# Deeper buffering for the item pipeline in the set-up phase, and a reordering of row-maximum work around the query chain in the tile loop

A Trainium2 kernel in raw Bass, reviewed for correctness before it was run.

## The reference

~~~python
import numpy as np
import jax
import jax.numpy as jnp
def _softmax(x, axis=-1):
    return jax.nn.softmax(x, axis=axis)
def _gelu(x):
    return jax.nn.gelu(x, approximate=True)
def _silu(x):
    return jax.nn.silu(x)
def _sigmoid(x):
    return jax.nn.sigmoid(x)
def _layernorm(x, axis=-1, eps=1e-05):
    m = jnp.mean(x, axis=axis, keepdims=True)
    v = jnp.var(x, axis=axis, keepdims=True)
    return (x - m) / jnp.sqrt(v + eps)
def _scatter_add(tgt, idx, src, axis=0):
    return tgt.at[idx].add(src)
def _segment_sum(src, seg, n):
    return jax.ops.segment_sum(src, seg, n)
kernel_name = 'mk_adj_seq_d1_adj_r2_d3fe24'
def setup_inputs(seed: int=0):
    np.random.seed(seed)
    _w = jnp.asarray
    def _rec_inputs():
        import jax
        import jax.numpy as jnp
        _gk = jax.random.key(seed)
        x = -0.000929 + 1 * jax.random.normal(jax.random.fold_in(_gk, 1), (4096, 128), jnp.float32)
        _a = jax.random.bernoulli(jax.random.fold_in(_gk, 2), 0.00390625, (4096, 4096))
        _a = jnp.logical_or(_a, jnp.swapaxes(_a, -1, -2))
        _a = jnp.logical_or(_a, jnp.eye(4096, dtype=bool))
        adj = _a.astype(jnp.int32)
        return (x, adj)
    x, adj = _rec_inputs()
    def _L0_gnn_setup():
        import jax, jax.numpy as jnp
        import numpy as np
        DIM = 128
        HEADS = 8
        DIM_FF = 512
        N = 2048
        HEAD_DIM = DIM // HEADS
        SCALE = HEAD_DIM ** (-0.5)
        def layer_norm(x, gamma, beta, eps=1e-05):
            mu = jnp.mean(x, axis=-1, keepdims=True)
            var = jnp.var(x, axis=-1, keepdims=True)
            return (x - mu) * jax.lax.rsqrt(var + eps) * gamma + beta
        key = jax.random.key(seed)
        ks = jax.random.split(key, 8)
        x = jax.random.normal(ks[0], (N, DIM), dtype=jnp.float32)
        adj = jax.random.randint(ks[1], (N, N), 0, 2, dtype=jnp.int32)
        adj = adj.at[jnp.arange(N), jnp.arange(N)].set(1)
        s = 1.0 / np.sqrt(DIM)
        w_qkv = jax.random.normal(ks[2], (DIM, 3 * DIM), dtype=jnp.float32) * s
        w_proj = jax.random.normal(ks[3], (DIM, DIM), dtype=jnp.float32) * s
        b_proj = jnp.zeros((DIM,), jnp.float32)
        w1 = jax.random.normal(ks[4], (DIM, DIM_FF), dtype=jnp.float32) * s
        b1 = jnp.zeros((DIM_FF,), jnp.float32)
        w2 = jax.random.normal(ks[5], (DIM_FF, DIM), dtype=jnp.float32) / np.sqrt(DIM_FF)
        b2 = jnp.zeros((DIM,), jnp.float32)
        g1 = jnp.ones((DIM,), jnp.float32)
        be1 = jnp.zeros((DIM,), jnp.float32)
        g2 = jnp.ones((DIM,), jnp.float32)
        be2 = jnp.zeros((DIM,), jnp.float32)
        return {'x': x, 'adj': adj, 'w_qkv': w_qkv, 'w_proj': w_proj, 'b_proj': b_proj, 'w1': w1, 'b1': b1, 'w2': w2, 'b2': b2, 'g1': g1, 'be1': be1, 'g2': g2, 'be2': be2}
    _L0_gnn_all = _L0_gnn_setup()
    _L0_gnn_in = {k: v for k, v in _L0_gnn_all.items() if k in ('w_qkv', 'w_proj', 'b_proj', 'w1', 'b1', 'w2', 'b2', 'g1', 'be1', 'g2', 'be2')}
    del _L0_gnn_all
    return {'x': x, 'adj': adj, 'L0_gnn_w_qkv': _L0_gnn_in['w_qkv'], 'L0_gnn_w_proj': _L0_gnn_in['w_proj'], 'L0_gnn_b_proj': _L0_gnn_in['b_proj'], 'L0_gnn_w1': _L0_gnn_in['w1'], 'L0_gnn_b1': _L0_gnn_in['b1'], 'L0_gnn_w2': _L0_gnn_in['w2'], 'L0_gnn_b2': _L0_gnn_in['b2'], 'L0_gnn_g1': _L0_gnn_in['g1'], 'L0_gnn_be1': _L0_gnn_in['be1'], 'L0_gnn_g2': _L0_gnn_in['g2'], 'L0_gnn_be2': _L0_gnn_in['be2']}
def reference(x, adj, L0_gnn_w_qkv, L0_gnn_w_proj, L0_gnn_b_proj, L0_gnn_w1, L0_gnn_b1, L0_gnn_w2, L0_gnn_b2, L0_gnn_g1, L0_gnn_be1, L0_gnn_g2, L0_gnn_be2):
    import jax
    import jax.numpy as jnp
    def _L0_gnn_ref(x, adj, w_qkv, w_proj, b_proj, w1, b1, w2, b2, g1, be1, g2, be2):
        import jax, jax.numpy as jnp
        import numpy as np
        DIM = 128
        HEADS = 8
        DIM_FF = 512
        N = 2048
        HEAD_DIM = DIM // HEADS
        SCALE = HEAD_DIM ** (-0.5)
        def layer_norm(x, gamma, beta, eps=1e-05):
            mu = jnp.mean(x, axis=-1, keepdims=True)
            var = jnp.var(x, axis=-1, keepdims=True)
            return (x - mu) * jax.lax.rsqrt(var + eps) * gamma + beta
        n = x.shape[0]
        qkv = layer_norm(x, g1, be1) @ w_qkv
        qkv = qkv.reshape(n, 3, HEADS, HEAD_DIM)
        q, k, v = (qkv[:, 0], qkv[:, 1], qkv[:, 2])
        scores = jnp.einsum('nhd,mhd->hnm', q, k) * SCALE
        mask = (adj != 0)[None, :, :]
        scores = jnp.where(mask, scores, -jnp.inf)
        attn = jax.nn.softmax(scores, axis=-1)
        out = jnp.einsum('hnm,mhd->nhd', attn, v).reshape(n, DIM)
        x = x + out @ w_proj + b_proj
        h2 = layer_norm(x, g2, be2)
        ff = jax.nn.gelu(h2 @ w1 + b1) @ w2 + b2
        return x + ff
    x = _L0_gnn_ref(x, adj, L0_gnn_w_qkv, L0_gnn_w_proj, L0_gnn_b_proj, L0_gnn_w1, L0_gnn_b1, L0_gnn_w2, L0_gnn_b2, L0_gnn_g1, L0_gnn_be1, L0_gnn_g2, L0_gnn_be2)
    return x
_drawn_inputs = setup_inputs
def setup_inputs(seed=0):
    import zlib
    import numpy as np
    out = dict(_drawn_inputs(seed))
    spreads = {'L0_gnn_b_proj': (0.0, 0.1),
     'L0_gnn_b1': (0.0, 0.1),
     'L0_gnn_b2': (0.0, 0.1),
     'L0_gnn_g1': (1.0, 0.2),
     'L0_gnn_be1': (0.0, 0.1),
     'L0_gnn_g2': (1.0, 0.2),
     'L0_gnn_be2': (0.0, 0.1)}
    factors = {}
    for name, (base, spread) in spreads.items():
        noise = np.random.default_rng([zlib.crc32(name.encode()), seed]).standard_normal(out[name].shape)
        drawn = base * np.exp(spread * noise) if base else spread * noise
        out[name] = jnp.asarray(drawn.astype(out[name].dtype))
    for name, factor in factors.items():
        out[name] = (out[name] * factor).astype(out[name].dtype)
    return out
~~~

## The kernel before

This version passed the check below.

Parts that the change does not touch are left out, as marked.

~~~python
import numpy as np
import concourse.bass as bass
from concourse import mybir
from contextlib import ExitStack
F32 = mybir.dt.float32
BF16 = mybir.dt.bfloat16
FP8 = mybir.dt.float8e4
I32 = mybir.dt.int32
ALU = mybir.AluOpType
ACT = mybir.ActivationFunctionType
AX = mybir.AxisListType
N, DIM, HEADS, DIM_FF = 4096, 128, 8, 512
HD = DIM // HEADS
SCALE = HD ** -0.5
EPS = 1e-5
BIG = 2.0 ** 100
TILE = 512
TILES = N // TILE
SUB = TILE // 128
SUBS = N // 128
MB = N // 128
CHUNKS = N // 512
Q_PART = [0, 0, 1, 1, 0, 2]
K_PART = [0, 1, 0, 1, 2, 0]
STACK = HD * len(Q_PART)
KROWS = STACK + 3
PAIR = 2
HG = 2
GROUPS = HG * MB
EXPS = GROUPS * 2
ROWS = SUB * HEADS * CHUNKS
SPLIT_OPS = 5
LAG = 2
SLOTS = 7
FC = DIM_FF // 128
ROW_START, ROW_END = 4, 59
POOL_MASK = (7, 11, 15, 19, 23)
ROW_LESS = {**{g: 4 for g in range(4, 11)}, **{g: 3 for m in POOL_MASK for g in (m, m + MB)}, 11: 0, 13: 1, 38: 0}
ADJ_W = 1024
ADJ_C = N // ADJ_W
FILL_B = {1 + h: ("q", h) for h in range(HEADS)}
for _j, _steps in enumerate([(9, 13, 16, 17), (22, 26, 27, 29), (30, 31, 34, 36), (40, 41, 44, 45)]):
    FILL_B.update({g: ("mask", _j, f) for f, g in enumerate(_steps)})
for _j, _steps in enumerate([(33, 35), (38, 42), (52, 53), (61, 62)]):
    FILL_B.update({g: ("shift", _j, half) for half, g in enumerate(_steps)})
FILL_C = {37: ("sum", 0)}
FILL_D = {10: ("sum", 1), 12: ("proj",), 18: ("h2t",), 20: ("up", 0), 21: ("up", 1), 24: ("up", 2), 25: ("up", 3),
          32: ("down",)}
CONVERT = {}
for _j, _steps in enumerate([(0, 1, 2, 3), (21, 22, 25, 26), (33, 34, 35, 36), (47, 49, 50, 53)]):
    CONVERT.update({g: (_j + 1, f) for f, g in enumerate(_steps)})
SPLIT = {21: 0, 33: 1, 47: 2, 59: 3}
assert len({**FILL_B, **FILL_C, **FILL_D}) == len(FILL_B) + len(FILL_C) + len(FILL_D)
NB, ND = len(FILL_B), len(FILL_C) + len(FILL_D)
SQRT_STEP = 14
GELU_STEP = 28
STORE_STEP = 36
SEEN_STEP = 50
ITEMS = HEADS * (1 + CHUNKS)
ROW_LAG = 4
FIRST_STEPS = ITEMS + ROW_LAG
FIRST_FILLS = ADJ_C * SUB
FIRST_MASKS = {18 + 3 * n: n for n in range(FIRST_FILLS)}
DVE_MASKS = {3: 2, 5: 3}
POOL_FIRST_MASKS = {10 + 4 * k: 4 + k for k in range(FIRST_FILLS - 4)}
POOL_NEXT_MASKS = {60: 0, 64: 1, 68: 2}
POOL_ONES = {11 + 8 * h: h for h in range(HEADS)}
def first_rows(st):
    n = st - ROW_LAG
    return (n % HEADS, n // HEADS - 1) if n >= HEADS else (None, None)
def fills_before(i):
    if isinstance(i, int):
        if i == 0:
            return FIRST_FILLS
        return FIRST_FILLS + NB * min(i, TILES - 1) + len(FILL_C) * i + len(FILL_D) * (i - 1)
    return i * (NB + ND) + (FIRST_FILLS - len(FILL_D))
def fill_plan(b, c, d):
    steps = {**(FILL_B if b else {}), **(FILL_C if c else {}), **(FILL_D if d else {})}
    return {g: (n, steps[g]) for n, g in enumerate(sorted(steps))}
def pool_masked(m):
    return m in POOL_MASK
POOL_PAIRS = {}
for _g in range(GROUPS):
    if pool_masked(_g % MB):
        for _q in range(2):
            POOL_PAIRS[_g, _q] = len(POOL_PAIRS)
NP = len(POOL_PAIRS)
OTHER_PAIRS = {}
for _g in range(GROUPS):
    if not pool_masked(_g % MB):
        for _q in range(2):
            OTHER_PAIRS[_g, _q] = len(OTHER_PAIRS)
NO = len(OTHER_PAIRS)
assert not pool_masked(MB - 1) and not pool_masked(0)
def row_units(g):
    free = [k for k in range(ROW_START, ROW_END) if k not in ROW_LESS]
    spread = ROWS - sum(ROW_LESS.values())
    first = sum(n for k, n in ROW_LESS.items() if k < g) + spread * sum(k < g for k in free) // len(free)
    if g in ROW_LESS:
        return list(range(first, first + ROW_LESS[g]))
    if g not in free:
        return []
    return list(range(first, first + spread * (free.index(g) + 1) // len(free) - spread * free.index(g) // len(free)))
TURNS_OF_6 = next(n for n in range(0, EXPS, 6) if (EXPS - n) % 7 == 0)
PLACE = [n % 6 if n < TURNS_OF_6 else (n - TURNS_OF_6) % 7 for n in range(EXPS)]
# ... lines 106 to 119 left out
def program(nc, x, adj, w_qkv, w_proj, b_proj, w1, b1, w2, b2, g1, be1, g2, be2, const, out):
    with ExitStack() as ctx:
        def sb(name, shape, dt):
            return ctx.enter_context(nc.sbuf_tensor(name, shape, dt))
        def sem(name):
            return ctx.enter_context(nc.semaphore(name))
        xnT_dram = nc.dram_tensor("xnT_dram", (TILES, DIM, TILE), F32, kind="Internal").ap()
        k_stack = sb("k_stack", [KROWS, HEADS, N], BF16)
        q_stack = [sb(f"q_stack{p}", [KROWS, HEADS, TILE], BF16) for p in range(2)]
        v_ones = sb("v_ones", [128, MB, HEADS, HD + 1], F32)
        probs = sb("probs", [128, SLOTS, PAIR * TILE], F32)
        mask_t = [sb(f"mask_t{p}", [128, MB, TILE], FP8) for p in range(2)]
        adj_in = sb("adj_in", [128, 2, ADJ_W], I32)
        row_mask = sb("row_mask", [128, 2, N], BF16)
# ... lines 134 to 145 left out
        b1_col = sb("b1_col", [128, FC], F32)
        xq = sb("xq", [DIM, TILE], F32)
        q_hi = sb("q_hi", [STACK, TILE], BF16)
        q_rest = sb("q_rest", [STACK, TILE], F32)
        q_mid = sb("q_mid", [STACK, TILE], BF16)
        masked_out = sb("masked_out", [128, 2, 512], BF16)
        row_max = sb("row_max", [128, SUB, HEADS, CHUNKS], F32)
        neg_max = sb("neg_max", [128, SUB, HEADS], F32)
        max_part = sb("max_part", [128, SUB, HEADS, 3], BF16)
        max_rest = sb("max_rest", [128, SUB, HEADS], F32)
        attn = sb("attn", [128, HG, TILE], F32)
        recip = sb("recip", [128, TILE], F32)
        x_res = sb("x_res", [128, SUB, DIM], F32)
        rows2 = sb("rows2", [128, SUB, DIM], F32)
        h2T = sb("h2T", [128, TILE], F32)
        hidden = sb("hidden", [128, FC, TILE], F32)
        stats = sb("stats", [128, SUB, 6], F32)
        mean_var = sb("mean_var", [128, SUB, 2], F32)
        inv_var = sb("inv_var", [128, SUB], F32)
        rstd = sb("rstd", [128, SUB], F32)
        x_all = probs[:, 0:4, :].rearrange("p a b -> p (a b)").rearrange("p (t d) -> p t d", d=DIM)
        wk_rep = probs[:, 4, 0:HEADS * STACK].rearrange("p (h r) -> p h r", r=STACK)
        wqkv = probs[:, 5, 0:3 * DIM]
        xn_rows = [rows2[:, :, :], x_res[:, :, :]]
        xnT = [attn[:, p, :] for p in range(2)]
        item_hi = [hidden[0:STACK, 0, 256 * p:256 * p + 256].bitcast(BF16) for p in range(2)]
        item_mid = [hidden[0:STACK, 1, 256 * p:256 * p + 256].bitcast(BF16) for p in range(2)]
        item_rest = [hidden[0:STACK, 2 + p, :] for p in range(2)]
        late_mask = mask_t[1][:, :, :].rearrange("p m n -> p (m n)").bitcast(BF16).rearrange("p (a n) -> p a n", a=2)
        first_mask = [row_mask[:, 0, :], row_mask[:, 1, :], late_mask[:, 0, :], late_mask[:, 1, :]]
        score_ps = ctx.enter_context(nc.psum_tensor("score_ps", [128, 4, 512], F32))
        row_ps = ctx.enter_context(nc.psum_tensor("row_ps", [128, 2, 512], F32))
        pv_ps = ctx.enter_context(nc.psum_tensor("pv_ps", [128, 512], F32))
        aux_ps = ctx.enter_context(nc.psum_tensor("aux_ps", [128, 512], F32))
        aux_bf = aux_ps[:, :].bitcast(BF16)
        consts_in, x_first, x_in, w_in, wp_in = sem("consts_in"), sem("x_first"), sem("x_in"), sem("w_in"), sem("wp_in")
        wp_clear, set_up, k_ones, w_rep = sem("wp_clear"), sem("set_up"), sem("k_ones"), sem("w_rep")
        ln1_step, xnT_ready, xnT_stored = sem("ln1_step"), sem("xnT_ready"), [sem(f"xnT_stored{p}") for p in range(2)]
        stage_full, v_done = sem("stage_full"), sem("v_done")
        item_full, hi_done, rest_done, mid_done, item_done = (sem("item_full"), sem("hi_done"), sem("rest_done"),
                                                              sem("mid_done"), sem("item_done"))
        shift_full, shift_stored = sem("shift_full"), sem("shift_stored")
        scores_bounded, exps_bounded = sem("scores_bounded"), sem("exps_bounded")
        probs_masked, gelu_done, pv_clear = sem("probs_masked"), sem("gelu_done"), sem("pv_clear")
        adj_loaded = [sem(f"adj_loaded{p}") for p in range(2)]
        mask_done, neg_max_done, split_step = sem("mask_done"), sem("neg_max_done"), sem("split_step")
# ... lines 192 to 197 left out
        norm_done, x_res_in, ln2_step, out_stored = sem("norm_done"), sem("x_res_in"), sem("ln2_step"), sem("out_stored")
        passed = {e.engine: sem(f"passed_{n}") for n, e in (("pool", nc.gpsimd), ("act", nc.scalar), ("dve", nc.vector))}
        LN_STEPS = 3 * SUB + 2
        LN_STATS = 2 * SUB + 2
        def layer_norm_stats(wait_chain, chain, src):
            for s in range(SUB):
                nc.vector.bn_stats(stats[:, s, :], src[:, s, :]).then_inc(chain, 1)
            wait_chain(SUB)
            settled(nc.vector)
            for s in range(SUB):
                nc.vector.bn_aggr(mean_var[:, s, :], stats[:, s, :]).then_inc(chain, 1)
            wait_chain(2 * SUB)
            nc.vector.tensor_scalar(inv_var[:, :], mean_var[:, :, 1], EPS, None, ALU.add).then_inc(chain, 1)
            wait_chain(2 * SUB + 1)
            nc.vector.reciprocal(inv_var[:, :], inv_var[:, :]).then_inc(chain, 1)
        def layer_norm_apply(chain, src, dst):
            for s in range(SUB):
                nc.vector.tensor_scalar(dst[:, s, :], src[:, s, :], mean_var[:, s, 0:1], rstd[:, s:s + 1],
                                        ALU.subtract, ALU.mult).then_inc(chain, 1)
        def settled(eng):
# ... lines 218 to 220 left out
        def _(sp):
# ... lines 222 to 251 left out
            with sp.Fori(SUB, SUBS) as n:
                for c in range(ADJ_C):
                    sp.wait_ge(mask_done, n * ADJ_C + (c - 1))
                    load_adj(n, c, c % 2)
        @block.gpsimd
        def _(pool):
            nc.gpsimd.memset(wp_pad[:, :, :], 0.0).then_inc(wp_clear, 1)
            nc.gpsimd.memset(ones_row[:, :], 1.0).then_inc(set_up, 1)
            nc.gpsimd.memset(v_ones[:, :, :, HD:HD + 1], 1.0).then_inc(k_ones, 1)
            two_ones = float(np.array([0x3F803F80], np.uint32).view(np.float32)[0])
            def convert(target, c, half, times):
                pool.wait_ge(adj_loaded[half], 16 * times)
                settled(pool)
                nc.gpsimd.tensor_scalar(target[:, c * ADJ_W:(c + 1) * ADJ_W], adj_in[:, half, :],
                                        0.0, -BIG, ALU.is_equal, ALU.mult).then_inc(mask_done, 1)
            def split(full, rest, part, start):
                nc.gpsimd.tensor_copy(part[0], full).then_inc(split_step, 1)
                pool.wait_ge(split_step, start + 1)
                settled(pool)
                nc.gpsimd.tensor_tensor(rest, full, part[0], ALU.subtract).then_inc(split_step, 1)
                pool.wait_ge(split_step, start + 2)
                settled(pool)
                nc.gpsimd.tensor_copy(part[1], rest).then_inc(split_step, 1)
                pool.wait_ge(split_step, start + 3)
                settled(pool)
                nc.gpsimd.tensor_tensor(rest, rest, part[1], ALU.subtract).then_inc(split_step, 1)
                pool.wait_ge(split_step, start + 4)
                settled(pool)
                nc.gpsimd.tensor_copy(part[2], rest).then_inc(split_step, 1)
            def split_first():
                pool.wait_ge(neg_max_done, SUB)
                split(neg_max[:, :, :], max_rest[:, :, :], [max_part[:, :, :, k] for k in range(3)], 0)
            def split_max(n, place):
                pool.wait_ge(neg_max_done, n + 1)
                settled(pool)
                split(neg_max[:, place, :], max_rest[:, place, :], [max_part[:, place, :, k] for k in range(3)],
                      n * SPLIT_OPS - (SUB - 1) * SPLIT_OPS)
            for n in range(ITEMS):
                blk, h = n // HEADS, n % HEADS
                dst = q_stack[0][0:STACK, h, :] if blk == 0 else k_stack[0:STACK, h, 512 * (blk - 1):512 * blk]
                pool.wait_ge(mid_done, n + 1)
                nc.gpsimd.tensor_tensor(dst, item_rest[n % 2], item_mid[n % 2], ALU.add).then_inc(item_done, 1)
                if n in POOL_FIRST_MASKS:
                    k = POOL_FIRST_MASKS[n]
                    if k == 4:
                        pool.wait_ge(mask_done, 4)
                    convert(first_mask[k % SUB], k // SUB, k % 2, k // 2 + 1)
                if n in POOL_NEXT_MASKS:
                    f = POOL_NEXT_MASKS[n]
                    pool.wait_ge(row_done, (2 * f + 2) * HEADS * SUB)
                    convert(row_mask[:, 0, :], f, f % 2, SUB * ADJ_C // 2 + f // 2 + 1)
                if n in POOL_ONES:
                    pool.wait_ge(item_done, n + 1)
                    nc.gpsimd.memset(k_stack[STACK:KROWS, POOL_ONES[n], :].bitcast(F32), two_ones).then_inc(k_ones, 1)
                    pool.wait_ge(k_ones, 2 + POOL_ONES[n])
            split_first()
            convert(row_mask[:, 0, :], ADJ_C - 1, (ADJ_C - 1) % 2, SUB * ADJ_C // 2 + (ADJ_C - 1) // 2 + 1)
            def mask_probs(i, par, g):
                for q in range(2):
                    pool.wait_ge(exps_bounded, i * NP + (POOL_PAIRS[g, q] + 1))
                    view = probs[:, slot(g, q), :].rearrange("p (a n) -> p a n", a=PAIR)
                    keep = mask_t[par][:, g % MB, :].unsqueeze(1).broadcast_to([128, PAIR, TILE])
                    settled(pool)
                    nc.gpsimd.tensor_tensor(view, view, keep, ALU.mult).then_inc(probs_masked, 1)
            def convert_next(i, j, f):
                if f == 0:
# ... lines 318 to 320 left out
            def body(i, par, b, c, d):
                for g in range(GROUPS):
                    if c and g >= 1 and pool_masked((g - 1) % MB):
                        mask_probs(i, par, g - 1)
                    if b and g in SPLIT:
# ... lines 326 to 330 left out
        def _(act):
            def store_mask(dest, f, j):
                src = aux_bf.rearrange("p (a m n) -> p a m n", a=2, m=4)
                dst = dest[:, 8 * f:8 * f + 8, 128 * j:128 * (j + 1)].rearrange("p (a m) n -> p a m n", a=2)
                theirs = [a for a in range(2) if pool_masked(8 * f + 4 * a + 3)]
                assert sum(pool_masked(8 * f + m) for m in range(8)) == len(theirs)
                settled(act)
                if theirs == [0, 1]:
                    nc.scalar.activation(dst[:, :, 0:3, :], src[:, :, 0:3, :], ACT.Copy, scale=-1.0 / BIG,
                                         saturate=False)
                    last = nc.scalar.activation(dst[:, :, 3, :], src[:, :, 3, :], ACT.Copy, scale=1.0 / BIG,
                                                bias=1.0, saturate=False)
                else:
                    ours = 8 - len(theirs)
                    src, dst = aux_bf.rearrange("p (m n) -> p m n", m=8), dest[:, 8 * f:8 * f + 8, 128 * j:128 * (j + 1)]
                    last = nc.scalar.activation(dst[:, 0:ours, :], src[:, 0:ours, :], ACT.Copy, scale=-1.0 / BIG,
                                                saturate=False)
                    if theirs:
                        assert theirs == [1]
                        last = nc.scalar.activation(dst[:, 7, :], src[:, 7, :], ACT.Copy, scale=1.0 / BIG,
                                                    bias=1.0, saturate=False)
                last.then_inc(aux_free, 1)
# ... lines 353 to 358 left out
            def transposed_rows(c):
                act.wait_ge(stage_full, 2 * c + 1)
                if c >= 3:
                    act.wait_ge(xnT_stored[c % 2], 16 * ((c - 1) // 2))
                nc.scalar.activation(xnT[c % 2], pv_ps[:, :], ACT.Identity, scale=gb[:, 0:1],
                                     bias=gb[:, 1:2]).then_inc(xnT_ready, 1)
                if c > 0:
# ... lines 366 to 368 left out
            act.wait_ge(consts_in, 16 * 8)
            act.wait_ge(k_ones, 1)
            transposed_rows(0)
            for st in range(FIRST_STEPS):
                c, k = st // HEADS, st % HEADS
                if k == 0 and 1 <= c < CHUNKS:
                    transposed_rows(c)
                if st < ITEMS:
                    act.wait_ge(item_full, st + 1)
                    if st >= 2:
                        act.wait_ge(rest_done, st - 1)
                    col = 0 if st < HEADS else 2
                    nc.scalar.activation(item_hi[st % 2], score_ps[0:STACK, st % 4, :], ACT.Identity,
                                         scale=part_coef[0:STACK, col:col + 1]).then_inc(hi_done, 1)
                if 2 <= st <= ITEMS + 1:
                    n = st - 2
                    col = 1 if n < HEADS else 3
                    act.wait_ge(rest_done, n + 1)
                    if n >= 2:
                        act.wait_ge(item_done, n - 1)
                    nc.scalar.activation(item_mid[n % 2], item_rest[n % 2], ACT.Identity,
                                         scale=part_coef[0:STACK, col:col + 1]).then_inc(mid_done, 1)
                if k == 4 and c < CHUNKS:
                    act.wait_ge(stage_full, 2 * c + 2)
                    nc.scalar.copy(v_ones[:, c * SUB:(c + 1) * SUB, :, 0:HD],
                                   pv_ps[:, :].rearrange("p (s h d) -> p s h d", s=SUB, h=HEADS)).then_inc(v_done, 1)
                if k == 5 and c + 1 < CHUNKS:
                    root(c + 1)
                if st in FIRST_MASKS:
                    n = FIRST_MASKS[st]
                    act.wait_ge(aux_full, n + 1)
                    store_mask(mask_t[0], n // SUB, n % SUB)
            for j in range(SUB):
                act.wait_ge(shift_full, j + 1)
                nc.scalar.copy(q_stack[0][STACK:KROWS, :, 128 * j:128 * (j + 1)],
                               score_ps[STACK:KROWS, 2 * (j % 2):2 * (j % 2) + 2, :]
                               .rearrange("p b n -> p (b n)").rearrange("p (h n) -> p h n", h=HEADS))\
                  .then_inc(shift_stored, 1)
            act.wait_ge(xnT_stored[0], 16 * (TILES // 2 - 1))
            act.wait_ge(xnT_stored[1], 16 * (TILES // 2))
            x_view = x.rearrange("(t s p) d -> t p s d", p=128, s=SUB)
            out_view = out.rearrange("(t s p) d -> t p s d", p=128, s=SUB)
            def tile_of(view, t):
                return view[t] if isinstance(t, int) else view[bass.ds(t, 1)].rearrange("a p s d -> p (a s) d")
            def exp_bounded(i, g, q):
                act.wait_ge(scores_bounded, i * NP + (POOL_PAIRS[g, q] + 1))
                nc.scalar.activation(probs[:, slot(g, q), :], probs[:, slot(g, q), :], ACT.Exp,
                                     scale=-1.0).then_inc(exps_bounded, 1)
            def body(i, par, b, c, d):
# ... lines 418 to 420 left out
                for g in range(GROUPS):
                    if g == 0:
                        act.wait_ge(aux_free, base)
                        if b:
                            src = xnT_dram[i + 1] if isinstance(i, int) else \
                                xnT_dram[bass.ds(i + 1, 1)].rearrange("a p n -> p (a n)")
                            act.dma_start(xq[:, :], src).then_inc(xq_loaded, 16)
# ... lines 428 to 441 left out
                    elif what[0] == "h2t":
                        nc.scalar.activation(h2T[:, :], aux_ps[:, :], ACT.Identity, scale=gb[:, 2:3],
                                             bias=gb[:, 3:4]).then_inc(aux_free, 1)
                    elif what[0] == "up":
                        nc.scalar.activation(hidden[:, what[1], :], aux_ps[:, :], ACT.Identity,
                                             bias=b1_col[:, what[1]:what[1] + 1]).then_inc(aux_free, 1)
                    if d and g == LAG:
                        act.wait_ge(pv_done, i * GROUPS)
                        nc.scalar.copy(attn[:, 1, :], pv_ps[:, :]).then_inc(attn_ready, 1)
                    if c and g == MB + LAG:
                        act.wait_ge(pv_done, i * GROUPS + MB)
                        nc.scalar.copy(attn[:, 0, :], pv_ps[:, :]).then_inc(attn_ready, 1)
                    if c:
                        for q in range(2):
# ... lines 456 to 460 left out
                            if pool_masked(g % MB):
                                nc.scalar.activation(probs[:, slot(g, q), :], scores, ACT.Relu, scale=-1.0)\
                                  .then_inc(scores_bounded, 1)
                            else:
                                nc.scalar.activation(probs[:, slot(g, q), :], scores, ACT.Exp)\
                                  .then_inc(probs_done, 1)
                                if g > 0 and q == 0 and pool_masked((g - 1) % MB):
                                    exp_bounded(i, g - 1, 1)
                        if pool_masked(g % MB):
                            exp_bounded(i, g, 0)
                    if d and g == GELU_STEP:
                        act.wait_ge(aux_free, base + plan[25][0] + 1)
                        nc.scalar.activation(hidden[:, :, :].rearrange("p f n -> p (f n)"),
                                             hidden[:, :, :].rearrange("p f n -> p (f n)"),
                                             ACT.Gelu_apprx_tanh).then_inc(gelu_done, 1)
                    if d and g == SQRT_STEP:
# ... lines 477 to 484 left out
            act.wait_ge(out_stored, 16 * TILES)
        @block.vector
        def _(dve):
            def stats1(c):
# ... lines 489 to 497 left out
            def row_maximum(total, j, h, ch, mask, slot):
                settled(dve)
                nc.vector.tensor_tensor_reduce(
                    out=masked_out[:, (total - 1) % 2, :], in0=row_ps[:, (total - 1) % 2, :],
                    in1=mask[:, ch * 512:(ch + 1) * 512], scale=1.0, scalar=-3.0e38,
                    op0=ALU.add, op1=ALU.max, accum_out=row_max[:, slot, h, ch:ch + 1]).then_inc(row_done, 1)
            def first_masks(k):
                dve.wait_ge(adj_loaded[k % 2], 16 * (k // 2 + 1))
                nc.vector.tensor_scalar(first_mask[k % SUB][:, 0:ADJ_W], adj_in[:, k % 2, :],
                                        0.0, -BIG, ALU.is_equal, ALU.mult).then_inc(mask_done, 1)
            dve.wait_ge(x_first, 16)
            stats1(0)
            first_masks(0)
            apply1(0)
            dve.wait_ge(w_in, 16)
            for r in range(len(Q_PART)):
                nc.vector.tensor_scalar(wq_rep[:, :, HD * r:HD * (r + 1)],
                                        wqkv[:, 0:DIM].rearrange("p (h d) -> p h d", d=HD), SCALE, None,
                                        ALU.mult).then_inc(w_rep, 1)
                nc.vector.tensor_copy(wk_rep[:, :, HD * r:HD * (r + 1)],
                                      wqkv[:, DIM:2 * DIM].rearrange("p (h d) -> p h d", d=HD)).then_inc(w_rep, 1)
            dve.wait_ge(consts_in, 16 * 8)
            nc.vector.tensor_copy(ident_bf[:, :], ident[:, :]).then_inc(w_rep, 1)
            nc.vector.tensor_scalar(neg_ident[:, :], ident[:, :], -BIG, None, ALU.mult).then_inc(w_rep, 1)
            first_masks(1)
            for st in range(FIRST_STEPS):
                blk, h = st // HEADS, st % HEADS
                if 1 <= st <= ITEMS:
                    n = st - 1
                    dve.wait_ge(hi_done, n + 1)
                    if n >= 2:
                        dve.wait_ge(item_done, n - 1)
                    nc.vector.tensor_tensor(item_rest[n % 2], score_ps[0:STACK, n % 4, :], item_hi[n % 2],
                                            ALU.add).then_inc(rest_done, 1)
                if st in DVE_MASKS:
                    first_masks(DVE_MASKS[st])
                rh, ch = first_rows(st)
                if rh is not None:
                    for j in range(SUB):
                        u = ch * (HEADS * SUB) + rh * SUB + j
                        dve.wait_ge(row_full, u + 1)
                        if rh == 0:
                            dve.wait_ge(mask_done, ch // 2 * SUB + j + 1)
                        row_maximum(u + 1, j, rh, ch, first_mask[j], j)
                if h == 1 and blk + 1 < CHUNKS:
                    stats1(blk + 1)
                if h == 6 and blk + 1 < CHUNKS:
                    apply1(blk + 1)
            dve.wait_ge(v_done, CHUNKS)
            nc.vector.memset(pv_ps[:, :], 0.0).then_inc(pv_clear, 1)
            dve.wait_ge(row_done, ROWS)
            nc.vector.tensor_reduce(neg_max[:, :, :], row_max[:, :, :, :], AX.X, ALU.max,
                                    negate=True).then_inc(neg_max_done, SUB)
            def maximum(i, u):
                j, h, ch = u // (HEADS * CHUNKS), u // CHUNKS % HEADS, u % CHUNKS
                if h == 0 and ch == 0:
                    dve.wait_ge(neg_max_done, (i + 1) * SUB + (j - 1))
                dve.wait_ge(row_full, (i + 1) * ROWS + (u + 1))
                if h == 0 and ch % 2 == 0:
                    dve.wait_ge(mask_done, (i + 1) * (SUB * ADJ_C) + (j * ADJ_C + ch // 2 + 1))
                row_maximum(u + 1, j, h, ch, row_mask[:, j % 2, :], j % 2)
                if u % (HEADS * CHUNKS) == HEADS * CHUNKS - 1:
                    dve.wait_ge(split_step, SPLIT_OPS * (1 + i * SUB + (j - 1)))
                    dve.wait_ge(row_done, (i + 1) * ROWS + (u + 1))
                    nc.vector.tensor_reduce(neg_max[:, j % 2, :], row_max[:, j % 2, :, :], AX.X, ALU.max,
                                            negate=True).then_inc(neg_max_done, 1)
            def body(i, par, b, c, d):
                nxt = 1 - par
                base = fills_before(i)
                plan = fill_plan(b, c, d)
                for g in range(GROUPS):
                    rows = row_units(g) if b else []
                    for u in rows[0:2]:
                        maximum(i, u)
                    if b and 3 <= g <= HEADS + 2:
                        h = g - 3
                        dve.wait_ge(q_mid_done, i * HEADS + (h + 1))
                        if h == 0 and not (isinstance(i, int) and i == 0):
                            dve.wait_ge(probs_done, i * NO)
                        nc.vector.scalar_tensor_tensor(q_stack[nxt][0:STACK, h, :], q_mid[:, :],
                                                       part_coef[0:STACK, 1:2], q_rest[:, :], ALU.mult,
                                                       ALU.add).then_inc(q_done, 1)
                    pos, what = plan.get(g - 1, (0, (None,)))
                    if what[0] == "q":
                        dve.wait_ge(q_hi_done, i * HEADS + (what[1] + 1))
                        dve.wait_ge(q_done, i * HEADS + what[1])
                        nc.vector.scalar_tensor_tensor(q_rest[:, :], q_hi[:, :], part_coef[0:STACK, 0:1],
                                                       aux_ps[0:STACK, :], ALU.mult, ALU.add).then_inc(aux_free, 1)
                    elif what[0] == "sum":
                        dve.wait_ge(aux_full, base + pos + 1)
                        if not (isinstance(i, int) and i == 0):
                            dve.wait_ge(norm_done, i * HG - what[1])
                        nc.vector.reciprocal(recip[:, :], aux_ps[:, :]).then_inc(aux_free, 1)
                        dve.wait_ge(aux_free, base + pos + 1)
                        nc.vector.tensor_tensor(attn[:, what[1], :], attn[:, what[1], :], recip[:, :], ALU.mult)\
                          .then_inc(norm_done, 1)
                    elif what[0] == "proj":
                        dve.wait_ge(aux_full, base + pos + 1)
                        dve.wait_ge(x_res_in, i * 16)
                        nc.vector.tensor_tensor(x_res[:, :, :].rearrange("p s d -> p (s d)"), aux_ps[:, :],
                                                x_res[:, :, :].rearrange("p s d -> p (s d)"), ALU.add)\
                          .then_inc(aux_free, 1)
                        dve.wait_ge(aux_free, base + pos + 1)
                        layer_norm_stats(lambda k: dve.wait_ge(ln2_step, (i - 1) * LN_STEPS + k), ln2_step, x_res)
                    elif what[0] == "down":
                        dve.wait_ge(aux_full, base + pos + 1)
                        nc.vector.tensor_tensor(rows2[:, :, :].rearrange("p s d -> p (s d)"), aux_ps[:, :],
                                                x_res[:, :, :].rearrange("p s d -> p (s d)"), ALU.add)\
                          .then_inc(aux_free, 1)
                    if d and g == SQRT_STEP + 1:
                        dve.wait_ge(rstd_done, TILES + i)
                        layer_norm_apply(ln2_step, x_res, rows2)
                    for u in rows[2:]:
                        maximum(i, u)
            run_iterations(dve, body)
        @block.tensor
        def _(pe):
            pe.wait_ge(consts_in, 16 * 8)
            pe.wait_ge(w_rep, 2 * len(Q_PART) + 2)
            def transpose_mask(mask, f):
                for m in range(8):
                    last = nc.tensor.transpose(aux_bf[:, 128 * m:128 * (m + 1)],
                                               mask[:, (8 * f + m) * 128:(8 * f + m + 1) * 128], ident_bf[:, :])
                last.then_inc(aux_full, 1)
            def transpose_shift(bank, slot, half):
                for k in range(4):
                    last = nc.tensor.matmul(bank[STACK:KROWS, 128 * k:128 * (k + 1)],
                                            max_part[:, slot, 4 * half + k, :], ident_bf[:, :], start=True, stop=True)
                return last
            def transpose_rows(c):
                pe.wait_ge(ln1_step, (c + 1) * LN_STEPS)
# ... lines 629 to 632 left out
            def first_row_scores(h, ch):
                pe.wait_ge(item_done, HEADS * (ch + 1) + h + 1)
                for j in range(SUB):
                    u = ch * (HEADS * SUB) + h * SUB + j
# ... lines 637 to 642 left out
            for st in range(FIRST_STEPS):
# ... lines 644 to 646 left out
                if st < ITEMS:
                    chunk = max(blk - 1, 0)
                    pe.wait_ge(xnT_ready, chunk + 1)
                    if st >= 4:
                        pe.wait_ge(rest_done, st - 3)
                    nc.tensor.matmul(score_ps[0:STACK, st % 4, :], (wq_rep if blk == 0 else wk_rep)[:, h, :],
                                     xnT[chunk % 2], start=True, stop=True).then_inc(item_full, 1)
                if first_rows(st)[0] is not None:
# ... lines 655 to 669 left out
            for j in range(SUB):
                if j >= 2:
                    pe.wait_ge(shift_stored, j - 1)
                for half in range(2):
                    last = transpose_shift(score_ps[:, 2 * (j % 2) + half, :], j, half)
                last.then_inc(shift_full, 1)
            pe.wait_ge(shift_stored, SUB)
# ... lines 677 to 728 left out
            def fill(i, nxt, base, pos, what):
# ... lines 730 to 742 left out
                elif what[0] == "sum":
                    pe.wait_ge(attn_ready, i * HG + (1 if what[1] == 0 else 0))
                    last = nc.tensor.matmul(aux_ps[:, :], sum_sel[:, :], attn[:, what[1], :], start=True, stop=True)
                elif what[0] == "proj":
# ... lines 747 to 806 left out
def kernel(**inputs):
# ... lines 808 to 814 left out
    args = [nc.dram_tensor(n, a.shape, mybir.dt.from_np(a.dtype), kind="ExternalInput").ap()
            for n, a in arrays.items()]
    out = nc.dram_tensor("out", (N, DIM), F32, kind="ExternalOutput").ap()
# ... lines 818 to 821 left out
~~~

## The change

The set-up phase splits each projected q or k block into three bf16 parts through PE, ScalarE, VectorE and GpSimd. The change gives the `item_rest` and `item_mid` stages four buffers instead of two, borrowing `h2T` and slot 6 of `probs`, which are idle at that point, so that GpSimd may fall further behind before it stalls the others. In the tile loop VectorE takes only one row unit before its part of the query chain in steps 2 to 10, so that chain is served sooner. Step 13, where VectorE has the projection and the layer-norm statistics, no longer carries a row unit.

~~~diff
--- before.py
+++ after.py
@@ -34,9 +34,9 @@
 SLOTS = 7
 FC = DIM_FF // 128
 ROW_START, ROW_END = 4, 59
 POOL_MASK = (7, 11, 15, 19, 23)
-ROW_LESS = {**{g: 4 for g in range(4, 11)}, **{g: 3 for m in POOL_MASK for g in (m, m + MB)}, 11: 0, 13: 1, 38: 0}
+ROW_LESS = {**{g: 4 for g in range(4, 11)}, **{g: 3 for m in POOL_MASK for g in (m, m + MB)}, 11: 0, 13: 0, 38: 0}
 ADJ_W = 1024
 ADJ_C = N // ADJ_W
 FILL_B = {1 + h: ("q", h) for h in range(HEADS)}
 for _j, _steps in enumerate([(9, 13, 16, 17), (22, 26, 27, 29), (30, 31, 34, 36), (40, 41, 44, 45)]):
@@ -56,8 +56,9 @@
 GELU_STEP = 28
 STORE_STEP = 36
 SEEN_STEP = 50
 ITEMS = HEADS * (1 + CHUNKS)
+DEPTH = 4
 ROW_LAG = 4
 FIRST_STEPS = ITEMS + ROW_LAG
 FIRST_FILLS = ADJ_C * SUB
 FIRST_MASKS = {18 + 3 * n: n for n in range(FIRST_FILLS)}
@@ -168,10 +169,11 @@
         wqkv = probs[:, 5, 0:3 * DIM]
         xn_rows = [rows2[:, :, :], x_res[:, :, :]]
         xnT = [attn[:, p, :] for p in range(2)]
         item_hi = [hidden[0:STACK, 0, 256 * p:256 * p + 256].bitcast(BF16) for p in range(2)]
-        item_mid = [hidden[0:STACK, 1, 256 * p:256 * p + 256].bitcast(BF16) for p in range(2)]
-        item_rest = [hidden[0:STACK, 2 + p, :] for p in range(2)]
+        item_mid = [view[0:STACK, 256 * p:256 * p + 256].bitcast(BF16) for view in (hidden[:, 1, :], h2T) for p in range(2)]
+        item_rest = [hidden[0:STACK, 2, :], hidden[0:STACK, 3, :],
+                     probs[0:STACK, 6, 0:TILE], probs[0:STACK, 6, TILE:2 * TILE]]
         late_mask = mask_t[1][:, :, :].rearrange("p m n -> p (m n)").bitcast(BF16).rearrange("p (a n) -> p a n", a=2)
         first_mask = [row_mask[:, 0, :], row_mask[:, 1, :], late_mask[:, 0, :], late_mask[:, 1, :]]
         score_ps = ctx.enter_context(nc.psum_tensor("score_ps", [128, 4, 512], F32))
         row_ps = ctx.enter_context(nc.psum_tensor("row_ps", [128, 2, 512], F32))
@@ -289,9 +291,9 @@
             for n in range(ITEMS):
                 blk, h = n // HEADS, n % HEADS
                 dst = q_stack[0][0:STACK, h, :] if blk == 0 else k_stack[0:STACK, h, 512 * (blk - 1):512 * blk]
                 pool.wait_ge(mid_done, n + 1)
-                nc.gpsimd.tensor_tensor(dst, item_rest[n % 2], item_mid[n % 2], ALU.add).then_inc(item_done, 1)
+                nc.gpsimd.tensor_tensor(dst, item_rest[n % DEPTH], item_mid[n % DEPTH], ALU.add).then_inc(item_done, 1)
                 if n in POOL_FIRST_MASKS:
                     k = POOL_FIRST_MASKS[n]
                     if k == 4:
                         pool.wait_ge(mask_done, 4)
@@ -383,11 +385,11 @@
                 if 2 <= st <= ITEMS + 1:
                     n = st - 2
                     col = 1 if n < HEADS else 3
                     act.wait_ge(rest_done, n + 1)
-                    if n >= 2:
-                        act.wait_ge(item_done, n - 1)
-                    nc.scalar.activation(item_mid[n % 2], item_rest[n % 2], ACT.Identity,
+                    if n >= DEPTH:
+                        act.wait_ge(item_done, n - DEPTH + 1)
+                    nc.scalar.activation(item_mid[n % DEPTH], item_rest[n % DEPTH], ACT.Identity,
                                          scale=part_coef[0:STACK, col:col + 1]).then_inc(mid_done, 1)
                 if k == 4 and c < CHUNKS:
                     act.wait_ge(stage_full, 2 * c + 2)
                     nc.scalar.copy(v_ones[:, c * SUB:(c + 1) * SUB, :, 0:HD],
@@ -524,11 +526,11 @@
                 blk, h = st // HEADS, st % HEADS
                 if 1 <= st <= ITEMS:
                     n = st - 1
                     dve.wait_ge(hi_done, n + 1)
-                    if n >= 2:
-                        dve.wait_ge(item_done, n - 1)
-                    nc.vector.tensor_tensor(item_rest[n % 2], score_ps[0:STACK, n % 4, :], item_hi[n % 2],
+                    if n >= DEPTH:
+                        dve.wait_ge(item_done, n - DEPTH + 1)
+                    nc.vector.tensor_tensor(item_rest[n % DEPTH], score_ps[0:STACK, n % 4, :], item_hi[n % 2],
                                             ALU.add).then_inc(rest_done, 1)
                 if st in DVE_MASKS:
                     first_masks(DVE_MASKS[st])
                 rh, ch = first_rows(st)
@@ -566,9 +568,10 @@
                 base = fills_before(i)
                 plan = fill_plan(b, c, d)
                 for g in range(GROUPS):
                     rows = row_units(g) if b else []
-                    for u in rows[0:2]:
+                    ahead = 1 if b and 2 <= g <= HEADS + 2 else 2
+                    for u in rows[0:ahead]:
                         maximum(i, u)
                     if b and 3 <= g <= HEADS + 2:
                         h = g - 3
                         dve.wait_ge(q_mid_done, i * HEADS + (h + 1))
@@ -606,9 +609,9 @@
                           .then_inc(aux_free, 1)
                     if d and g == SQRT_STEP + 1:
                         dve.wait_ge(rstd_done, TILES + i)
                         layer_norm_apply(ln2_step, x_res, rows2)
-                    for u in rows[2:]:
+                    for u in rows[ahead:]:
                         maximum(i, u)
             run_iterations(dve, body)
         @block.tensor
         def _(pe):
~~~

## The check

The check is the build for the chip, then a run in the instruction-level simulator with its race detector on. The run must end, and the outputs must be finite and agree with the reference within bounds. The ways it can end:

A. it passes
B. a data race: two accesses to the same memory (SBUF, PSUM or DRAM) that nothing orders, a PSUM bank conflict among them
C. a semaphore race: a wait that different increments can meet, or an increment or clear that is not ordered with a wait and can change what the wait sees
D. deadlock or hang: instructions wait on each other for ever, whether the build finds the cycle, the simulator stops, or the run times out
E. NaN or inf turns up in an output or on the way
F. wrong values: finite, but they differ from the reference by more than the check allows
G. a read of memory that was never written or still holds another tile's data, or an access out of bounds
H. the build refuses the kernel: no space, an operand or instruction that the hardware rules do not allow, or a check of the builder such as low-precision accumulation
I. the chip stops the program with an error

## The review, before the run

**`item_rest`, four deep.** VectorE writes `item_rest[n % DEPTH]`. ScalarE reads it for `item_mid`, and GpSimd reads it for the final add. For n >= 4 VectorE waits `item_done >= n - DEPTH + 1`, that is n-3, so items 0 to n-4 are finished. GpSimd increments `item_done` in order, after `mid_done >= n + 1`. ScalarE's read of item n-4 is therefore covered too. At n=4 the wait is 1, which is item 0, the last user of buffer 0. Safe.

**`item_mid`, four deep.** ScalarE writes, GpSimd reads, and the same count n-3 protects reuse. Both users index by `n % DEPTH`. Safe.

**Stages left at their old depth.** `item_hi[st % 2]` still waits `rest_done >= st - 1`. `score_ps[.., st % 4, ..]` still waits `rest_done >= st - 3`. Neither used the relaxed wait for its safety.

**Borrowed memory.** `x_all` takes slots 0-3 of `probs`, `wk_rep` slot 4 and `wqkv` slot 5, so slot 6 has no other set-up alias in the shown code. The two halves 0:512 and 512:1024 do not overlap. The halves of `h2T` are 256 fp32 each, or 512 bf16, on 96 partitions, which matches the other views.

**Handing slot 6 and `h2T` to the loop.** `TURNS_OF_6` is 30, so slot 6 is first an exp target at n=36. By then ScalarE has waited for `shift_full`. That follows `split_first`, `neg_max_done`, `row_done` at 256, and the last row scores, which wait `item_done` 72. `h2T` is next written at step 19 of a later iteration. Both are ordered.

**Ordering the tighter waits might have given by accident.** `apply1(blk + 1)` rewrites the `xn_rows` buffer of chunk blk-1. VectorE has by then waited `hi_done` for an item of block blk, whose matmul follows that chunk's transposes on PE. The mask rewrites at n=60, 64 and 68 wait on `row_done` 64, 128 and 192. PE needs only items up to 23, 39 and 55 for those. No cycle.

**Row distribution.** `ROW_LESS` now sums to 51 instead of 52 over 18 keys. That leaves 205 units for 37 free steps, and together they are again 256. PE presumably takes its units from the same function. Unit 63 lands in step 20 (60..65), unit 127 in step 32 (124..129), unit 191 first in step 46, and unit 255 in step 58. Each is the same step as before, one ahead of `SPLIT` at 21, 33, 47 and 59. The mask conversions at 21, 33 and 47 also remain behind the rows they overwrite. Empty steps already existed at 11 and 38.

**`ahead`: the place that deserves the least trust.** `row_ps` has two banks, so PE's fourth row of a step needs VectorE to finish the second. In steps 4 to 10 that second row now follows the query ops. Those need `q_mid_done` for head g-3 and `q_hi_done` for the fill of step g-1.

A deadlock would need PE to issue that fill after the fourth row of step g, or ScalarE to do its query work after the exps of step g. ScalarE's visible fill handling stands before the exps. VectorE reads `plan.get(g - 1)`, which fits PE issuing that fill one step earlier. The fill of step g waits for `aux_free` from VectorE, and that now needs one row beforehand rather than two. The unit order itself is kept by `rows[0:ahead]` and `rows[ahead:]`. PE's loop body is not shown, so some risk stays.

**Head readiness.** Steps 4 to 10 cover units 0..26, heads 0 to 3. VectorE makes `q_stack` for head h at step h+3, always earlier than its rows.

**Semaphores.** `item_done`, `rest_done` and `mid_done` each have one incrementing engine, and no totals changed.

**Numerics, dtypes, build.** The arithmetic and operand types are unchanged. No SBUF is added, and slicing an access pattern again is already done elsewhere. The new buffers are written before they are read.

Chances: A 88%, B 4%, C 1%, D 4%, E 0.5%, F 1%, G 0.5%, H 0.8%, I 0.2%.

Forecast: A.

## The result

The version passed the check.

## Which parts matter

Each of these was run through the same check:

- the change without its part at lines 172 to 293 (from `item_mid = [hidden[0:STACK, 1, 256 * p:256 * p + 256].bitcast(BF16) fo`) of the kernel before: was refused by the build ("IndexError: list index out of range /   line 820, in kernel: program(nc, *args, out) /   line 331, in program: @block.scalar")
- the change without its part at lines 387 to 389 (from `if n >= 2:`) of the kernel before: failed with a data race ("RaceCondition: Single-core race (core 0) / WRITE(hidden) without proper synchronization with prior op READ(hidden) which is Activation instruction #10, but this WRITE is only synchronized with Activation instructions through #9. / Prior Instruction I-1587 : ACT Activation wait:S[item_done]>=1 out=[dt.bfloat16@hidden_set+1024:[[4096, 96], [1, 512]]] in=[dt.float32@hidden_set+1024:[[2048, 96], [1, 512]], 0, dt.float32@part_coef_set+1:[[4, 96], [1, 1]], 0] func=ActivationFunctionType.Identity  update:S[mid_done]++1")
- the change without its part at lines 528 to 530 (from `if n >= 2:`) of the kernel before: read memory that it had not written, or went out of bounds ("RuntimeError: Attempt to read data for sbuf tensor probs (id: 10) accessed memory that's uninitialized")

## Why

**`item_rest` has three users that must agree on index and count.** VectorE writes `item_rest[n % DEPTH]`, ScalarE reads it for `item_mid`, and GpSimd reads it for the final add. VectorE's guard is `dve.wait_ge(item_done, n - DEPTH + 1)`, which is n-3. GpSimd raises `item_done` for item n only after `pool.wait_ge(mid_done, n + 1)`. One count therefore covers both earlier readers of item n-4. At n=4 the wait is 1, which is item 0, the last user of buffer 0.

**The runs with a part left out support this.** With ScalarE's lines left at `n % 2`, the tool reported a write to `hidden` unordered with an Activation that waits `S[item_done]>=1`. In the old lines the wait is n-1, so this is the `item_mid` step of item 2. Its input at `hidden_set+1024` is `item_rest[0]`. The next VectorE write to that buffer is item 4, which waits `item_done >= 1` and `hi_done >= 5`. On ScalarE the scaled copy of item 4 precedes the `item_mid` step of item 2, so neither wait reaches that read. With one index everywhere, the reader of buffer 0 is item 0, and the same wait suffices.

With VectorE's lines left at `n % 2`, ScalarE's third item reads `item_rest[2]`, the first half of `probs` slot 6. The tool reported uninitialised data in `probs`, so at that point the slot is not fully written by anything else. With the view lists and GpSimd's line left old, ScalarE's index 2 ran past a two-entry list and the build stopped.

**`item_mid` is guarded the same way.** `act.wait_ge(item_done, n - DEPTH + 1)` means GpSimd has read item n-4. VectorE's wait already implies it, because ScalarE also waits `rest_done >= n + 1`. A bound of `n - DEPTH` on both engines would let item n-4 still be in use in the early steps (not run).

**From step 13 on, VectorE's new wait adds nothing.** The rows of step st-1 belong to item st-5, and `first_row_scores` waits `item_done` st-4 before PE fills `row_ps`. At step st VectorE's own wait is n-3 = st-4. `DEPTH` equals `ROW_LAG`, so from there the row stream already bounds how far VectorE runs ahead.

**The borrowed memory is handed back in order.** Slot 6 is first an exp target at n=36, because `TURNS_OF_6` is 30. PE's last `first_row_scores` waits `item_done` 72, and `shift_full` comes after it on PE. ScalarE waits for `shift_full` before its tile loop, so GpSimd's last reads of slot 6 and `h2T` are over. The same two halves taken from any one of slots 0 to 5 would have overlapped `x_all`, `wk_rep` or `wqkv`.

**The row plan still covers every unit.** `ROW_LESS` sums to 51 over 18 keys, leaving 205 units for 37 free steps, 256 together. Unit 63 falls in step 20, still before `SPLIT` at 21.

**`ahead` changes only where row work sits on VectorE.** Steps 2 and 3 have no rows, so it acts in steps 4 to 10. `rows[0:ahead]` and `rows[ahead:]` keep the unit order, so the computed waits and parities in `maximum` stay the same.

**Not settled.** Neither `ahead` nor `ROW_LESS` was run alone, nor each new borrowed buffer by itself. PE's loop body is left out above, so the absence of a cycle in steps 4 to 10 rests on the whole version's pass.

## On a chip

The pass shows ordering and values, but not that the deeper buffering saves time on a chip. The Trainium skill's SBUF page says GpSimd shares a port pair with VectorE under an exclusive lock, which some VectorE instructions take, so how far GpSimd really lags may depend on contention that nothing shown here measures.

## The review in hindsight

The forecast was right, and the deciding step was the count for `item_rest`: "At n=4 the wait is 1, which is item 0, the last user of buffer 0", together with the remark that ScalarE's read is covered through `mid_done`. The run with ScalarE's old lines confirms exactly that dependence, because it failed when ScalarE read buffer 0 for item 2.

The hedge that slot 6 "has no other set-up alias in the shown code" was also borne out as far as the uninitialised read goes.

One link was left unmade. The review treated the relaxed wait on its own and did not compare `DEPTH` with `ROW_LAG`. `first_row_scores` and `row_full` already give the same bound from step 13 on, so the early steps are where VectorE's new wait matters. The place it trusted least, `ahead`, was argued from ScalarE's and VectorE's visible code. It was marked as open for PE. The whole version's pass shows that no deadlock came of it there, but PE's side of the argument is still not shown.

## What to carry to other kernels

When a ring of buffers is made deeper, list every engine that indexes it and check that all use the same modulus and that, with a semaphore raised once per finished item, each writer's reuse wait for item n comes to n - depth + 1. Runs here with one user left at the old modulus and wait gave a race and an uninitialised read, and a run with the buffer lists and GpSimd's index left old failed to build. When one semaphore guards several readers, trace how its increment follows each reader. For memory borrowed to widen the ring, find its next owner and the wait that puts the ring's last read before it.
